# A change to a kernel

A Trainium2 kernel in Tile. Each change is traced through the code before it is run; then its result is given, and at the end why.

## The kernel

This version passes the check below.

~~~python
from contextlib import ExitStack
import concourse.bass as bass
import concourse.tile as tile
from concourse import mybir
from concourse.masks import make_identity
from concourse._compat import with_exitstack
F32 = mybir.dt.float32
AF = mybir.ActivationFunctionType
ALU = mybir.AluOpType
AX = mybir.AxisListType
PSUM = bass.MemoryType.PSUM
DRAM = bass.MemoryType.DRAM
P = 128
TB = 1024
TQ = 256
NP = 7
ADD, SUB = ALU.add, ALU.subtract
SLOT_A = {1: 0, 2: 2, 4: 3, 3: 4, 5: 5, 6: 6, 7: 7}
SLOT_B = {1: 0, 2: 2, 3: 3, 4: 4, 5: 5, 6: 6, 7: 7}
PART_B = {1: 0, 2: 1, 3: 2, 4: 3, 5: 4, 6: 5, 7: 6}
PLAIN_A = {0: 0, 2: 1, 3: 2}
@with_exitstack
def cond_resid_kernel(
    ctx: ExitStack,
    tc: tile.TileContext,
    x: bass.AP,
    type_label: bass.AP,
    cat_ids: bass.AP,
    wi: bass.AP,
    wo: bass.AP,
    swi: bass.AP,
    swo: bass.AP,
    g1: bass.AP,
    g2: bass.AP,
    W: bass.AP,
    bvec: bass.AP,
    out: bass.AP,
):
    nc = tc.nc
    B, S, D = x.shape
    E, _, F = wi.shape
    NCAT = W.shape[0]
    NX = g2.shape[1]
    DC = D // P
    NG = F // P // 4
    NBB = S // TB
    NB = B * NBB
    assert DC == 4 and NG == 4
    const = ctx.enter_context(tc.tile_pool(name="const", bufs=1))
    qp = ctx.enter_context(tc.tile_pool(name="q", bufs=4))
    xp = ctx.enter_context(tc.tile_pool(name="xr", bufs=3))
    wp = ctx.enter_context(tc.tile_pool(name="w", bufs=12))
    snp = ctx.enter_context(tc.tile_pool(name="sn", bufs=6))
    topp = ctx.enter_context(tc.tile_pool(name="top", bufs=6))
    yp = ctx.enter_context(tc.tile_pool(name="y", bufs=1))
    bigp = ctx.enter_context(tc.tile_pool(name="big", bufs=1))
    iop = ctx.enter_context(tc.tile_pool(name="io", bufs=2))
    small = ctx.enter_context(tc.tile_pool(name="small", bufs=1))
    ps = ctx.enter_context(tc.tile_pool(name="ps", bufs=2, space=PSUM))
    dram = ctx.enter_context(tc.tile_pool(name="dram", bufs=1, space=DRAM))
    label, cat = [], []
    def read_ids():
        ids = const.tile([1, 2, B], type_label.dtype, name="ids")
        nc.sync.dma_start(out=ids[:, 0, :], in_=type_label.rearrange("(o b) -> o b", o=1))
        nc.sync.dma_start(out=ids[:, 1, :], in_=cat_ids.rearrange("(o b) -> o b", o=1))
        for b in range(B):
            label.append(nc.sync.value_load(ids[0:1, 0, b : b + 1], min_val=0, max_val=E - 1))
        for b in range(B):
            cat.append(nc.sync.value_load(ids[0:1, 1, b : b + 1], min_val=0, max_val=NCAT - 1))
    ident = const.tile([P, P], F32, name="ident")
    make_identity(nc, ident)
    ones = const.tile([P, P], F32, name="ones")
    nc.vector.memset(ones, 1.0)
    wi_v = wi.rearrange("e (c p) (r f) -> p (e c) r f", p=P, r=4)
    swi_v = swi.rearrange("e (c p) (r f) -> p (e c) r f", p=P, r=4)
    wo_v = wo.rearrange("e (r g p) d -> p (e r) g d", p=P, g=NG)
    swo_v = swo.rearrange("e (r g p) d -> p (e r) g d", p=P, g=NG)
    W_v = W.rearrange("e (c p) d -> p (e c) d", p=P)
    g1_v = g1.rearrange("(k p) d -> p k d", p=P)
    NE = 2 + B
    units = [(e, blk) for e in range(2) for blk in range(NB)]
    units += [(2 + b, b * NBB + t) for b in range(B) for t in range(NBB)]
    ws = {
        (e, kind, part): dram.tile(
            [P, 12 if part == "o" else 16, 512], F32, name=f"ws_{e}_{kind}_{part}"
        )
        for e in range(NE)
        for kind in range(2)
        for part in "ost"
    }
    xr = {blk: dram.tile([P, 16, TQ], F32, name=f"xr_{blk}") for blk in range(NB)}
    xs = {blk: dram.tile([P, NP, NP, TQ], F32, name=f"xs_{blk}") for blk in range(NB)}
    ys = {
        (j, blk): dram.tile([P, DC, TB], F32, name=f"ys_{j}_{blk}")
        for j in range(NX)
        for blk in range(NB)
    }
    def sums_a(eng, pick, put):
        a11, a12, a21, a22 = pick(0, 0), pick(1, 0), pick(0, 1), pick(1, 1)
        for o, i0, i1, op in (
            (put(5), a21, a22, ADD),
            (put(7), a11, a21, SUB),
            (put(6), put(5), a11, SUB),
            (put(3), a12, put(6), SUB),
        ):
            eng.tensor_tensor(o, i0, i1, op)
            yield
    class Prep:
        def __init__(self, e, kind):
            self.e, self.kind = e, kind
            self.todo = list(range(NG))
            self.left = {part: NG for part in "ost"}
            self.p, self.late, self.reading, self.free, self.since = [], [], 0, 0, 0
        def begin(self):
            if not self.todo:
                return
            g = self.todo.pop(0)
            self.since = clock[0]
            e, kind = self.e, self.kind
            t = bigp.tile([P, 2048], F32, tag="raw", bufs=1, name=f"pr_{e}_{kind}_{g}")
            raw = t.rearrange("p (q b d f) -> p q b d f", q=4, b=2, d=2)
            cols = slice(g * P, (g + 1) * P)
            for c in range(DC):
                if kind == 0 and e < 2:
                    src = swi_v[:, e * DC + c, :, cols]
                elif kind == 0:
                    src = wi_v[:, bass.ds(label[e - 2] * DC + c, 1), :, cols]
                    src = src.rearrange("p o r f -> p (o r) f")
                elif e < 2:
                    src = swo_v[:, e * 4 + c, g, :].rearrange("p (r f) -> p r f", r=4)
                else:
                    src = wo_v[:, bass.ds(label[e - 2] * 4 + c, 1), g, :]
                    src = src.rearrange("p o (r f) -> p (o r) f", r=4)
                src = src.rearrange("p (c d) f -> p c d f", c=2)
                a, b = divmod(c, 2)
                for k, q in enumerate((1, 2) if a else (0, 3)):
                    nc.sync.dma_start(out=raw[:, q, b, :, :], in_=src[:, k, :, :])
            place = lambda n: SLOT_A[n] - 4
            quad = {(0, 0): 0, (1, 0): 1, (1, 1): 2, (0, 1): 3}
            own = {}
            def view(part):
                if part not in own:
                    self.flush(1 << 30, part)
                    own[part] = bigp.tile(
                        [P, 1536 if part == "o" else 2048], F32, tag=part, bufs=1,
                        name=f"p{part}_{e}_{kind}_{g}",
                    )
                form = {
                    "s": "p (s b d f) -> p s b d f",
                    "o": "p (q s f) -> p q s f",
                    "t": "p (n s f) -> p n s f",
                }[part]
                return own[part].rearrange(form, s=4, f=P, **({"b": 2} if part == "s" else {}))
            def line(part, pick, put):
                gen = sums_a(nc.gpsimd, pick, put)
                def op(k):
                    next(gen)
                    if part != "t":
                        self.reading -= 1
                        self.free = clock[0] + 3
                    if k == 3:
                        self.late.append((clock[0] + 3, part, g, own[part]))
                return [lambda k=k: op(k) for k in range(4)]
            self.p += line(
                "o", lambda r, c: raw[:, 0:3, r, c, :], lambda n: view("o")[:, :, place(n), :]
            )
            self.p += line(
                "s", lambda r, c: raw[:, quad[r, c]], lambda n: view("s")[:, place(n)]
            )
            self.p += line(
                "t", lambda r, c: view("s")[:, :, r, c], lambda n: view("t")[:, :, place(n)]
            )
            self.reading = 8
        def flush(self, now, only="ost"):
            for job in list(self.late):
                due, part, g, t = job
                if due > now or part not in only:
                    continue
                self.late.remove(job)
                nc.sync.dma_start(
                    out=ws[self.e, self.kind, part][:, :, g * P : (g + 1) * P],
                    in_=t.rearrange("p (n f) -> p n f", f=P),
                )
                self.left[part] -= 1
        def step(self):
            self.flush(clock[0])
            done = self.can()
            if done:
                self.p.pop(0)()
            self.more()
            return done
        def can(self):
            return bool(self.p) and (len(self.p) != 12 or clock[0] >= self.since + 6)
        def more(self):
            if self.reading == 0 and (not self.p or clock[0] >= self.free):
                self.begin()
        def over(self):
            return not (self.todo or self.p or self.late)
        def force(self, part):
            self.more()
            while self.left[part]:
                if self.p:
                    self.p.pop(0)()
                self.more()
                if not self.p:
                    self.flush(1 << 30)
    xraw = {}
    def new_x(n):
        t = [xp.tile([P, 2, 4, TQ], F32, tag="xr", name=f"x_{n}_{a}") for a in range(2)]
        xraw[n] = t
        return t
    def keep_x(n):
        v = xr[units[n][1]].rearrange("p (a c q) f -> p a c q f", a=2, c=2)
        for a in range(2):
            nc.sync.dma_start(out=v[:, a], in_=xraw[n][a])
    def place_x(n, k, pt):
        q, h = divmod(k, 2)
        for a in range(2):
            nc.scalar.activation(
                xraw[n][a][:, :, q, h * P : (h + 1) * P], pt[:, 2 * a : 2 * a + 2, :], AF.Copy
            )
    def load_x(n, lag):
        blk = units[n][1]
        b, t0 = divmod(blk, NBB)
        new_x(n)
        xn = {}
        def fetch(k):
            r0 = t0 * TB + k * P
            xn[k] = iop.tile([P, D], F32, tag="xn", name=f"xn_{blk}_{k}")
            nc.scalar.dma_start(out=xn[k], in_=x[b, r0 : r0 + P, :])
        fetch(0)
        fetch(1)
        for _ in range(lag):
            yield
        for k in range(TB // P):
            pt = ps.tile([P, DC, P], F32, tag="m", name=f"pt_{blk}_{k}")
            for c in range(DC):
                nc.tensor.transpose(pt[:, c, :], xn[k][:, c * P : (c + 1) * P], ident)
            place_x(n, k, pt)
            if k + 2 < TB // P:
                fetch(k + 2)
            yield
        keep_x(n)
    later = []
    def first_x():
        new_x(0)
        half = [
            bigp.tile([P, 4, D], F32, tag=tag, bufs=1, name=f"xn_0_{h}")
            for h, tag in enumerate(("raw", "s"))
        ]
        def load(h, engines):
            src = x[0, h * 512 : (h + 1) * 512, :].rearrange("(k p) d -> p k d", p=P)
            for k, eng in zip((0, 2), engines):
                eng.dma_start(out=half[h][:, k : k + 2, :], in_=src[:, k : k + 2, :])
        load(0, (nc.sync, nc.scalar))
        later.append(lambda: load(1, (nc.sync, nc.sync)))
        for k in range(TB // P):
            h, k4 = divmod(k, 4)
            pt = ps.tile([P, DC, P], F32, tag="m", name=f"pt_0_{k}")
            for c in range(DC):
                nc.tensor.transpose(pt[:, c, :], half[h][:, k4, c * P : (c + 1) * P], ident)
            place_x(0, k, pt)
            if k in (3, 5, 7):
                yield
        keep_x(0)
    def reload_x(n):
        v = xr[units[n][1]].rearrange("p (a c q) f -> p a c q f", a=2, c=2)
        for a, t in enumerate(new_x(n)):
            nc.sync.dma_start(out=t, in_=v[:, a])
    x_ops = {}
    def fetch_parts(n, i):
        t = xp.tile([P, NP, TQ], F32, tag="xr", name=f"xs_{n}_{i}")
        nc.sync.dma_start(out=t, in_=xs[units[n][1]][:, i - 1])
        for k in PART_B:
            x_ops[n, i, k] = t[:, PART_B[k], :]
    def keep_parts(n, i):
        o = xs[units[n][1]][:, i - 1]
        quad, sums = parts_of[n, i]
        nc.sync.dma_start(out=o[:, 0, :], in_=quad[:, 0, 0, :])
        nc.sync.dma_start(out=o[:, 1:3, :], in_=quad[:, 1, :, :])
        nc.sync.dma_start(out=o[:, 3:7, :], in_=sums)
    parts_of = {}
    def x_sums(n):
        v = [t.rearrange("p b (c d) f -> p b c d f", c=2) for t in xraw[n]]
        b11, b12, b21, b22 = (v[r][:, :, c] for r in range(2) for c in range(2))
        new = lambda k: topp.tile([P, 4, TQ], F32, tag="top", name=f"x{k}_{n}")
        def outer(o, i0, i1):
            for b in range(2):
                nc.gpsimd.tensor_tensor(o[:, b], i0[:, b], i1[:, b], SUB)
                yield
        def inner(i, quad):
            t = new(f"i{i}")
            s = lambda k: t[:, SLOT_B[k] - 4, :]
            pk = lambda r, c: quad[:, r, c, :]
            for k, i0, i1 in (
                (5, pk(0, 1), pk(0, 0)),
                (6, pk(1, 1), s(5)),
                (7, pk(1, 1), pk(0, 1)),
                (4, pk(1, 0), s(6)),
            ):
                x_ops[n, i, k] = s(k)
                nc.gpsimd.tensor_tensor(s(k), i0, i1, SUB)
                yield
            for k, (r, c) in {1: (0, 0), 2: (1, 0), 3: (1, 1)}.items():
                x_ops[n, i, k] = quad[:, r, c, :]
            parts_of[n, i] = (quad, t)
        sq = lambda t: t.rearrange("p (b d) f -> p b d f", b=2)
        yield from inner(1, b11)
        yield "next"
        if n == 0:
            yield from inner(2, b21)
            yield "next"
        t1, t2 = sq(new("t1")), sq(new("t2"))
        yield from outer(t1, b12, b11)
        yield from outer(t2, b22, t1)
        yield from inner(6, t2)
        yield "next"
        if n:
            yield from inner(2, b21)
            yield "next"
        yield from inner(5, t1)
        yield from outer(b12, b22, b12)
        yield "next"
        yield from inner(7, b12)
        yield from outer(b21, b21, t2)
        yield "next"
        yield from inner(4, b21)
        yield "next"
        yield from inner(3, b22)
        yield "next"
    MAKES, LEAVES = range(NB + 1), range(1, NB + 1)
    SEQ_UP = [
        ("x", 1, 0), ("x", 1, 1), ("y", 5, 0), ("y", 5, 1), ("x", 6, 0), ("x", 6, 1),
        ("z", 2, 0), ("x", 7, 0), ("x", 7, 1), ("z", 2, 1), ("x", 4, 0), ("x", 4, 1),
        ("y", 3, 0), ("y", 3, 1),
    ]
    I_UP = lambda n: [1, 6, 2, 5, 7, 4, 3] if n else [1, 2, 6, 5, 7, 4, 3]
    I_DN = [1, 2, 3, 7, 6, 5, 4]
    SNAP = {6: "b", 7: "c"}
    SLOTS_DN = []
    for j, i in enumerate(I_DN):
        head = ("z2", "x6", "y5", "x7")
        if j == 0:
            head = ("x1", "y5", "x6", "z2", "x7")
        elif j == NP - 1:
            head = ("x6", "y5", "x7", "z2")
        SLOTS_DN += [(i, name) for name in head]
        if j + 1 < NP:
            SLOTS_DN.append((I_DN[j + 1], "x1"))
        SLOTS_DN += [(i, "x4"), (i, "y3")]
    K_UP = list(dict.fromkeys(k for _, k, _ in SEQ_UP))
    w_order = []
    for n in range(len(units)):
        w_order += [(n, 0, i, k) for i in I_UP(n) for k in K_UP]
        w_order += [(n, 1, i, int(name[1])) for i, name in SLOTS_DN]
    w_tiles, w_next = {}, [0]
    last_use = {(kind, i): at for at, (n, kind, i, k) in enumerate(w_order) if n == 0}
    clock = [0]
    preps = {}
    def ready(e, kind, part, need):
        if (e, kind) not in preps:
            return e == 0
        prep = preps[e, kind]
        if prep.left[part] and need:
            while prep_bg[0] is not prep:
                for other in "ost":
                    prep_bg[0].force(other)
                prep_bg.pop(0)
            prep.force(part)
        return not prep.left[part]
    def fetch_w(upto):
        while w_next[0] < min(upto, len(w_order)):
            n, kind, i, k = w_order[w_next[0]]
            e = units[n][0]
            si, sk = SLOT_A[i], SLOT_A[k]
            part = ("t" if sk >= 4 else "s") if si >= 4 else "o" if sk >= 4 else None
            if n == 0 and not begin.may(kind, i, k, w_used[0]):
                return
            if part and not ready(e, kind, part, w_next[0] < w_used[0] + 2):
                return
            w_next[0] += 1
            if n == 0 and begin.take(kind, i, k):
                continue
            t = wp.tile([P, NG, P], F32, tag="w", name=f"w_{n}_{kind}_{i}_{k}")
            flat = t.rearrange("p g f -> p (g f)")
            if si >= 4 and sk >= 4:
                nc.sync.dma_start(out=flat, in_=ws[e, kind, "t"][:, (si - 4) * 4 + sk - 4, :])
            elif si >= 4:
                nc.sync.dma_start(out=flat, in_=ws[e, kind, "s"][:, (si - 4) * 4 + sk, :])
            elif sk >= 4:
                nc.sync.dma_start(out=flat, in_=ws[e, kind, "o"][:, PLAIN_A[si] * 4 + sk - 4, :])
            else:
                (a, c), (b, d) = divmod(si, 2), divmod(sk, 2)
                row, col = 2 * a + b, 2 * c + d
                if kind == 0 and e < 2:
                    nc.sync.dma_start(out=flat, in_=swi_v[:, e * DC + row, col, :])
                elif kind == 0:
                    src = wi_v[:, bass.ds(label[e - 2] * DC + row, 1), col, :]
                    nc.sync.dma_start(out=flat, in_=src.rearrange("p o f -> p (o f)"))
                elif e < 2:
                    nc.sync.dma_start(
                        out=t, in_=swo_v[:, e * 4 + row, :, col * P : (col + 1) * P]
                    )
                else:
                    src = wo_v[:, bass.ds(label[e - 2] * 4 + row, 1), :, col * P : (col + 1) * P]
                    nc.sync.dma_start(out=t, in_=src.rearrange("p o g f -> p (o g) f"))
            w_tiles[n, kind, i, k] = t
    class First:
        def __init__(self, y):
            qa = qp.tile([P, 4096], F32, tag="q", name="first_a")
            qs = qp.tile([P, 4096], F32, tag="q", name="first_s")
            yf = y.rearrange("p c q t -> p (c q t)")
            cut = lambda t, h: t[:, h * 2048 : (h + 1) * 2048].rearrange(
                "p (b d f) -> p b d f", b=2, d=2
            )
            self.q = {(0, 1): cut(qa, 0), (0, 2): cut(yf, 0), (0, 4): cut(yf, 1), (0, 0): cut(qa, 1)}
            self.space = {5: cut(qs, 0), 6: cut(qs, 1), 7: self.q[0, 0], 3: self.q[0, 2]}
            self.late = []
            self.made = {}
            self.ahead = self.outer2(2)
            for i, (a, c) in ((1, (0, 0)), (0, (0, 1)), (4, (1, 1)), (2, (1, 0))):
                if i == 2:
                    later.pop()()
                nc.sync.dma_start(
                    out=self.q[0, i], in_=swi_v[:, 2 * a : 2 * a + 2, 2 * c : 2 * c + 2, :]
                )
        def second(self):
            for i, (a, c), tag in ((1, (0, 0), "raw"), (2, (1, 0), "o"), (0, (0, 1), "s"), (4, (1, 1), "t")):
                t = bigp.tile([P, 2048], F32, tag=tag, bufs=1, name=f"second_{i}")
                v = t.rearrange("p (b g d f) -> p b d g f", b=2, g=NG, d=2)
                self.q[1, i] = v
                for b in range(2):
                    nc.sync.dma_start(
                        out=t[:, b * 1024 : (b + 1) * 1024].rearrange("p (g f) -> p g f", g=NG),
                        in_=swo_v[:, 2 * a + b, :, c * 256 : (c + 1) * 256],
                    )
            t = xp.tile([P, 2048], F32, tag="xr", name="second_5")
            self.space2 = t.rearrange("p (b g d f) -> p b d g f", b=2, g=NG, d=2)
        def flush(self, keep=0):
            while len(self.late) > keep:
                o, t = self.late.pop(0)
                nc.sync.dma_start(out=o, in_=t)
        def sum_of(self, eng, kind, i, o, x0, x1, op):
            for b, d in ((0, 0), (1, 0), (0, 1), (1, 1)) if kind else ((0, slice(0, 2)), (1, slice(0, 2))):
                eng.tensor_tensor(o[:, b, d], x0[:, b, d], x1[:, b, d], op)
                yield
            self.q[kind, i] = o
            si = (SLOT_A[i] - 4) * 4
            for b in range(2) if kind else ():
                for d in range(2):
                    to = ws[0, kind, "s"][:, si + 2 * b + d, :].rearrange("p (g f) -> p g f", g=NG)
                    self.late.append((to, o[:, b, d]))
            if not kind:
                self.late.append(
                    (ws[0, kind, "s"][:, si : si + 4, :], o.rearrange("p b d f -> p (b d) f"))
                )
        def outer(self, which):
            q = {i: v for (kind, i), v in self.q.items() if kind == 0}
            for i in which:
                x0, x1, op = {
                    5: (q[0], q[4], ADD),
                    6: (q.get(5), q[1], SUB),
                    7: (q[1], q[0], SUB),
                    3: (q[2], q.get(6), SUB),
                }[i]
                for _ in self.sum_of(nc.vector, 0, i, self.space[i], x0, x1, op):
                    pass
                q[i] = self.q[0, i]
        def outer2(self, i):
            q = lambda k: self.q[1, k]
            make = lambda *args: self.sum_of(nc.gpsimd, 1, *args)
            if i == 2:
                yield from make(5, self.space2, q(0), q(4), ADD)
                yield from make(6, q(0), q(5), q(1), SUB)
            elif i == 3:
                yield from make(3, q(1), q(2), q(6), SUB)
            elif i == 7:
                yield from make(7, q(2), q(4), q(6), SUB)
        def may(self, kind, i, k, used):
            after = {(1, 3, 1): 1, (1, 7, 1): 2}.get((kind, i, k))
            return after is None or used > last_use[1, after]
        def take(self, kind, i, k):
            if kind == 1 and (i, k) in ((3, 1), (7, 1)):
                for _ in self.outer2(i):
                    pass
            quad = self.q[kind, i]
            blk = {n: quad[:, r, c] for n, (r, c) in
                   {1: (0, 0), 2: (1, 0), 0: (0, 1), 4: (1, 1)}.items()}
            if not kind:
                blk = {n: v.rearrange("p (g f) -> p g f", g=NG) for n, v in blk.items()}
            if k in (1, 2, 4):
                if kind == 1 or i in (1, 2, 5, 6):
                    w_tiles[0, kind, i, k] = blk[k]
                    return True
                self.flush()
                return False
            if k == 6 and (kind, i, 5) not in self.made:
                self.make(kind, i, 5, blk)
            if (kind, i, k) not in self.made:
                self.make(kind, i, k, blk)
            w_tiles[0, kind, i, k] = self.made[kind, i, k]
            return True
        def make(self, kind, i, k, blk):
            t = wp.tile([P, NG, P], F32, tag="w", name=f"w_0_{kind}_{i}_{k}")
            self.made[kind, i, k] = t
            x0, x1, op = {
                5: lambda: (blk[0], blk[4], ADD),
                6: lambda: (self.made[kind, i, 5], blk[1], SUB),
                7: lambda: (blk[1], blk[0], SUB),
                3: lambda: (blk[2], self.made[kind, i, 6], SUB),
            }[k]()
            eng = nc.gpsimd if kind == 1 or i in (4, 3) else nc.vector
            eng.tensor_tensor(t, x0, x1, op)
            self.flush(3 if kind else 1)
            si, sk = SLOT_A[i], SLOT_A[k] - 4
            if si < 4:
                o = ws[0, kind, "o"][:, PLAIN_A[si] * 4 + sk, :]
            else:
                o = ws[0, kind, "t"][:, (si - 4) * 4 + sk, :]
            self.late.append((o, t.rearrange("p g f -> p (g f)")))
    w_used = [0]
    def used_w():
        w_used[0] += 1
        fetch_w(w_used[0] + 12)
    prep_bg, other_bg = [], []
    def step(bg):
        while bg:
            try:
                next(bg[0][1])
                return
            except StopIteration:
                bg.pop(0)
    def prep_step():
        done = prep_bg[0].step()
        if prep_bg[0].over():
            prep_bg.pop(0)
        return done
    pace = [0.0]
    def prep_paced(rate):
        clock[0] += 1
        if prep_bg:
            prep_bg[0].flush(clock[0])
        pace[0] = min(pace[0] + rate, 4.0) if prep_bg else 0.0
        while prep_bg and pace[0] >= 1 and prep_step():
            pace[0] -= 1
    PULSES = 64
    pulse = const.tile([1, PULSES], F32, name="pulse")
    seen = const.tile([1, 1], F32, name="seen")
    pulses, debt = [0], [0]
    def prep_run(count):
        if not prep_bg:
            return
        debt[0] = min(debt[0] + count, 4) if count else 0
        most = count + 1
        ready = False
        while prep_bg and debt[0] and most:
            if prep_bg[0].can() and not ready:
                k = pulses[0] % PULSES
                pulses[0] += 1
                mark = pulse[:, k : k + 1]
                nc.vector.memset(mark, 0.0)
                nc.gpsimd.tensor_tensor(seen, mark, mark, ADD)
                ready = True
            if not prep_step():
                break
            debt[0] -= 1
            most -= 1
    def advance(gen, count=None):
        while count is None or count > 0:
            mark = next(gen, "next")
            if mark:
                return True
            if count is not None:
                count -= 1
        return False
    INNER = {11: (0, 0), 12: (0, 1), 21: (1, 0), 22: (1, 1)}
    def qtile(n, name):
        return qp.tile([P, 4096], F32, tag="q", name=f"{name}_{n}")
    def blk_of(t, cc):
        r, q = INNER[cc]
        o = (r * 2 + q) * 1024
        return t[:, o : o + 1024].rearrange("p (g t) -> p g t", g=NG)
    def quad_of(y, q):
        m1, n1 = INNER[q]
        v = y[:, 2 * m1 : 2 * m1 + 2, 2 * n1 : 2 * n1 + 2, :]
        return v.rearrange("p m q t -> p m (q t)")
    def make_tops(n, H, i, quad, tops, y=None):
        def b(cc):
            v = blk_of(H[quad], cc)
            return v if y is None else v.rearrange("p (a b) t -> p a (b t)", a=2)
        def new(k):
            if y is None:
                t = topp.tile([P, NG, TQ], F32, tag="top", name=f"t_{n}_{i}_{k}")
                tops[i, k] = [t[:, g, :] for g in range(NG)]
                return t
            v = quad_of(y, {5: 21, 6: 12, 7: 22, 4: 11}[k])
            tops[i, k] = [v[:, g // 2, g % 2 * TQ : (g % 2 + 1) * TQ] for g in range(NG)]
            return v
        t1 = new(5)
        nc.vector.tensor_tensor(t1, b(12), b(11), SUB)
        yield
        t2 = new(6)
        nc.vector.tensor_tensor(t2, b(22), t1, SUB)
        yield
        nc.vector.tensor_tensor(new(7), b(22), b(12), SUB)
        yield
        nc.vector.tensor_tensor(new(4), b(21), t2, SUB)
        yield
    def up(n, xg, tops, y):
        O = {}
        plan = {
            1: ("store", 11, None),
            6: ("acc", 21, 11 if n else 21),
            2: ("acc", 11, 11),
            5: ("store", 22, None),
            7: ("acc", 21, 21),
            4: ("acc", 21, 21),
            3: ("acc", 12, 12),
        }
        final = {2: 11, 4: 21, 3: 12}
        tg = iter(())
        for j, i in enumerate(I_UP(n)):
            mode, dst, src = plan[i]
            store = mode == "store"
            if dst not in O:
                O[dst] = qtile(n, f"h{dst}")
            if i == 5:
                O[12] = qtile(n, "h12")
            if n == 0 and i == 1:
                O[21] = qtile(n, "h21")
            half = lambda q, cc, d: blk_of(O[q], cc)[:, 2 * d : 2 * d + 2, :]
            bank, sn, seed = {}, {}, {}
            def relu(q, cc):
                v = blk_of(O[q], cc)
                nc.scalar.activation(v, v, AF.Relu)
            def wide(q, cc):
                o = blk_of(O[q], cc)
                nc.vector.tensor_tensor(o, blk_of(O[22], cc), blk_of(O[21], cc), ADD)
                if q == 22:
                    relu(22, cc)
            wides = {
                5: {11: (12, 11), 12: (12, 22), 13: (12, 21)},
                7: {1: (12, 12), 11: (22, 11), 13: (22, 22)},
                4: {1: (22, 21), 11: (22, 12)},
            }.get(i, {})
            done = False
            if i == (5 if n else 3):
                tg = make_tops(n, O, 1, 11, tops, y)
            top_at = {5: (2, 5), 3: (1, 11)}.get(i, ()) if n else (1, 3, 11, 13)
            for s, (bk, k, d) in enumerate(SEQ_UP):
                first = (bk, k) in (("x", 1), ("y", 5))
                if first:
                    bank[bk, d] = ps.tile(
                        [P, 2, TQ], F32, tag=bk, name=f"u{bk}_{n}_{i}_{d}"
                    )
                p = bank[bk, d]
                wt = w_tiles[n, 0, i, k]
                for g in range(2):
                    nc.tensor.matmul(
                        p[:, g, :],
                        lhsT=wt[:, 2 * d + g, :],
                        rhs=x_ops[n, i, k],
                        start=first and g == 0,
                        stop=True,
                        skip_group_check=True,
                    )
                if all(kk != k for _, kk, _ in SEQ_UP[s + 1 :]):
                    used_w()
                if k == 1:
                    z = bank["z", d] = ps.tile(
                        [P, 2, TQ], F32, tag="z", name=f"uz_{n}_{i}_{d}"
                    )
                    if store:
                        nc.scalar.activation(z, p, AF.Copy)
                    else:
                        nc.vector.tensor_tensor(z, p, half(src, 11, d), ADD)
                elif bk == "x" and k in SNAP:
                    t = snp.tile([P, 2, TQ], F32, tag="sn", name=f"us_{n}_{i}_{k}_{d}")
                    if store:
                        nc.scalar.activation(t, p, AF.Copy)
                    else:
                        nc.vector.tensor_tensor(
                            t, p, half(src, 12 if k == 6 else 22, d), ADD
                        )
                    sn[SNAP[k], d] = t
                    if k == 7:
                        nc.vector.tensor_tensor(
                            half(dst, 22, d), bank["y", d], t, ADD
                        )
                        if d == 1 and i in final:
                            relu(dst, 22)
                elif bk == "z":
                    nc.scalar.activation(
                        half(dst, 11, d), p, AF.Relu if i in final else AF.Copy
                    )
                elif k == 4:
                    if store:
                        nc.scalar.activation(half(dst, 21, d), p, AF.Copy)
                    else:
                        nc.vector.tensor_tensor(
                            half(dst, 21, d), p, half(src, 21, d), ADD
                        )
                    if d == 1 and i in final:
                        relu(dst, 21)
                elif k == 3:
                    nc.vector.tensor_tensor(half(dst, 12, d), p, sn["b", d], ADD)
                    if d == 1 and i in final:
                        relu(dst, 12)
                if s in wides:
                    wide(*wides[s])
                if n == 0 and i == 2:
                    for cc in {1: (11, 22), 2: (21,), 3: (12,)}.get(s, ()):
                        nc.scalar.activation(blk_of(O[21], cc), blk_of(O[11], cc), AF.Copy)
                if n == 0:
                    begin.outer({(2, 2): (7,), (6, 2): (3,)}.get((i, s), ()))
                    if (i, s) == (2, 2):
                        begin.second()
                    elif i in (5, 7) and s in (2, 5, 8, 11):
                        next(begin.ahead, None)
                    elif (i, s) == (4, 1):
                        for _ in begin.ahead:
                            pass
                if xg and j < 6 and not done and (
                    s >= 7 if i in (7, 4) else s % 2 == 0 or j == 0
                ):
                    done = advance(xg, 1)
                if s in top_at:
                    next(tg, None)
                prep_paced(RATE_UP[j])
                if n or j or s >= 4:
                    step(other_bg)
                if s == 4 and n not in MAKES and j + 2 < NP:
                    fetch_parts(n, I_UP(n)[j + 2])
            if xg and j < 6 and not done:
                advance(xg)
            if n in LEAVES:
                keep_parts(n, i)
        for _ in tg:
            pass
        return O
    def down(n, H, tops, y, prepare):
        e, blk = units[n]
        plan = {
            1: ("store", 21, None),
            2: ("acc", 11, 21),
            3: ("store", 12, None),
            7: ("store", 22, None),
            6: ("acc", 21, 21),
            5: ("store", 22, None),
            4: ("acc", 21, 21),
        }
        quad = {1: 11, 2: 21, 3: 22, 7: 12, 6: 22, 5: 11, 4: 21}
        bank, sn = {}, {}
        def yb(q, cc):
            (m1, n1), (m2, n2) = INNER[q], INNER[cc]
            return y[:, 2 * m1 + m2, 2 * n1 + n2, :]
        def outer_sum(o, i0, i1, blocks=(11, 12, 22, 21)):
            for cc in blocks:
                bl = lambda q: blk_of(H[q], cc)
                nc.vector.tensor_tensor(bl(o), bl(i0), bl(i1), SUB)
                yield
        def y_sums(m2, *pairs):
            for q, r in pairs:
                o = quad_of(y, q)[:, m2, :]
                nc.vector.tensor_tensor(o, o, quad_of(y, r)[:, m2, :], ADD)
        def chain(*gens):
            for g in gens:
                yield from g
        def operand(i, k):
            if k in (1, 2, 3):
                v = blk_of(H[quad[i]], {1: 11, 2: 21, 3: 22}[k])
                return [v[:, g, :] for g in range(NG)]
            return tops[i, k]
        def slot(i, name):
            mode, dst, src = plan[i]
            store = mode == "store"
            bk, k = name[0], int(name[1])
            first = name in ("x1", "y5")
            if first:
                bank[i, bk] = ps.tile([P, TQ], F32, tag=bk, name=f"d{bk}_{n}_{i}")
            p = bank[i, bk]
            wt = w_tiles[n, 1, i, k]
            op = operand(i, k)
            for g in range(NG):
                nc.tensor.matmul(
                    p,
                    lhsT=wt[:, g, :],
                    rhs=op[g],
                    start=first and g == 0,
                    stop=True,
                    skip_group_check=True,
                )
            used_w()
            if k == 1:
                z = bank[i, "z"] = ps.tile([P, TQ], F32, tag="z", name=f"dz_{n}_{i}")
                if store:
                    nc.scalar.activation(z, p, AF.Copy)
                else:
                    nc.vector.tensor_tensor(z, p, yb(src, 11), ADD)
            elif bk == "x" and k in SNAP:
                t = sn[i, SNAP[k]] = snp.tile(
                    [P, TQ], F32, tag="sn", name=f"ds_{n}_{i}_{k}"
                )
                if store:
                    nc.scalar.activation(t, p, AF.Copy)
                else:
                    nc.vector.tensor_tensor(t, p, yb(src, 12 if k == 6 else 22), ADD)
                if k == 7:
                    nc.vector.tensor_tensor(yb(dst, 22), bank[i, "y"], t, ADD)
            elif bk == "z":
                nc.scalar.activation(yb(dst, 11), p, AF.Copy)
            elif k == 4:
                if store:
                    nc.scalar.activation(yb(dst, 21), p, AF.Copy)
                else:
                    nc.vector.tensor_tensor(yb(dst, 21), p, yb(src, 21), ADD)
            elif k == 3:
                nc.vector.tensor_tensor(yb(dst, 12), p, sn[i, "b"], ADD)
        tp = lambda i: make_tops(n, H, i, quad[i], tops)
        def mix(*gens):
            for g in gens:
                next(g, None)
                yield
        t1 = lambda *cc: outer_sum(11, 12, 11, cc)
        t2 = lambda *cc: outer_sum(22, 22, 11, cc)
        t3 = lambda *cc: outer_sum(12, 22, 12, cc)
        t4 = lambda *cc: outer_sum(21, 21, 22, cc)
        def seventh():
            t = tp(7)
            return mix(t, t, t, t3(21), t, t2(11), t2(12))
        def sixth():
            t = tp(6)
            return mix(t, t2(22), t, t, t2(21), t)
        jobs = {
            1: lambda: chain(tp(2), t1(11, 12, 21)),
            2: lambda: chain(t1(22), tp(3), t3(11, 12, 22)),
            3: seventh,
            7: sixth,
            6: lambda: chain(tp(5), t4(11, 12, 22, 21)),
            5: lambda: tp(4),
            4: lambda: iter(()),
        }
        sums = {5: ((12, 21), (21, 22)), 4: ((12, 22), (22, 21))}
        at, second = {}, {}
        for i in I_DN:
            own = [s for s, (ii, name) in enumerate(SLOTS_DN) if ii == i and name != "x1"]
            at[min(own)] = i
            second[min(own) + 2] = i
        at[0] = at.pop(1)
        job = iter(())
        for s, (i, name) in enumerate(SLOTS_DN):
            if s in at:
                for _ in job:
                    pass
                job = jobs[at[s]]()
                y_sums(0, *sums.get(at[s], ()))
            elif s in second:
                y_sums(1, *sums.get(second[s], ()))
            slot(i, name)
            next(job, None)
            if name == "z2" and i != 1:
                next(job, None)
            prepare(s)
            prep_paced(0.0)
            prep_run(RUN_DN.get((i, name), 0))
            step(other_bg)
        for _ in job:
            pass
        if n + 1 == len(units):
            return
        slot_y = 0 if e >= 2 else e + 1
        yf = y.rearrange("p c q t -> p c (q t)")
        if blk % NBB == 0:
            nc.vector.tensor_copy(gin[blk // NBB][:, slot_y, :], yf[:, :, 0])
        nc.sync.dma_start(out=ys[slot_y, blk], in_=yf)
    gin = [const.tile([P, NX, DC], F32, name=f"gin_{b}") for b in range(B)]
    gates = {}
    def gate(b, lag):
        g1t = [bigp.tile([P, 4, D], F32, tag=t, bufs=1, name=f"g1{t}_{b}") for t in ("raw", "o", "t")]
        for j in range(NX):
            nc.sync.dma_start(out=g1t[j], in_=g1_v[:, j * DC : (j + 1) * DC, :])
        g2b = bigp.tile([P, D, NX], F32, tag="s", bufs=1, name=f"g2b_{b}")
        nc.sync.dma_start(out=g2b, in_=g2.rearrange("(o d) n -> o d n", o=1).to_broadcast([P, D, NX]))
        for _ in range(lag):
            yield
        hid = small.tile([P, D], F32, tag="hid", name=f"hid_{b}")
        for k in range(NX * DC):
            j, c = divmod(k, DC)
            col = gin[b][:, j, c : c + 1]
            if k == 0:
                nc.vector.tensor_scalar(hid, g1t[j][:, c, :], col, None, ALU.mult)
            else:
                nc.vector.scalar_tensor_tensor(hid, g1t[j][:, c, :], col, hid, ALU.mult, ADD)
            yield
        for _ in range(3):
            yield
        pg = ps.tile([P, D], F32, tag="m", name=f"pg_{b}")
        nc.tensor.matmul(pg, lhsT=ones, rhs=hid, start=True, stop=True)
        yield
        act = bigp.tile([P, D], F32, tag="raw", bufs=1, name=f"act_{b}")
        nc.scalar.activation(act, pg, AF.Relu)
        yield
        prod = bigp.tile([P, NX, D], F32, tag="o", bufs=1, name=f"prod_{b}")
        for j in range(NX):
            nc.vector.tensor_tensor(prod[:, j, :], act, g2b[:, :, j], ALU.mult)
            yield
        logit = small.tile([P, NX], F32, tag="logit", name=f"logit_{b}")
        nc.vector.tensor_reduce(logit, prod, AX.X, ALU.add)
        mx = small.tile([P, 1], F32, tag="mx", name=f"mx_{b}")
        nc.vector.tensor_reduce(mx, logit, AX.X, ALU.max)
        nc.vector.tensor_scalar(logit, logit, mx, None, ALU.subtract)
        ex = small.tile([P, NX], F32, tag="ex", name=f"ex_{b}")
        nc.scalar.activation(ex, logit, AF.Exp)
        yield
        sm = small.tile([P, 1], F32, tag="sm", name=f"sm_{b}")
        nc.vector.tensor_reduce(sm, ex, AX.X, ALU.add)
        rs = small.tile([P, 1], F32, tag="rs", name=f"rs_{b}")
        nc.vector.reciprocal(rs, sm)
        g = small.tile([P, NX], F32, tag="g", name=f"g_{b}", bufs=2)
        nc.vector.tensor_scalar(g, ex, rs, None, ALU.mult)
        gates[b] = g
        yield
    NT = TB // P
    def layer1_weights(blk, lag, also=None):
        b = blk // NBB
        brow = small.tile([1, D], F32, tag="brow", name=f"brow_{blk}")
        nc.sync.dma_start(out=brow, in_=bvec[bass.ds(cat[b], 1), :])
        w1 = bigp.tile([P, DC, D], F32, tag="s", bufs=1, name=f"w1_{blk}")
        nc.sync.dma_start(out=w1, in_=W_v[:, bass.ds(cat[b] * DC, DC), :])
        bias = small.tile([P, D], F32, tag="bias", name=f"bias_{blk}")
        for k in range(lag):
            yield
            if k == 5 and also:
                also()
        for c in range(DC):
            v = w1[:, c, c * P : (c + 1) * P]
            nc.vector.tensor_tensor(v, v, ident, ADD)
        yield
        pb = ps.tile([P, D], F32, tag="m", name=f"pb_{blk}")
        nc.tensor.matmul(pb, lhsT=ones[0:1, :], rhs=brow, start=True, stop=True)
        nc.vector.tensor_copy(bias, pb)
        l1[blk] = (w1, bias)
        yield
    l1, po = {}, {}
    def layer1_mm(blk, t, mixed):
        po[t] = ps.tile([P, D], F32, tag="m", name=f"po_{blk}_{t}")
        for c in range(DC):
            nc.tensor.matmul(
                po[t], lhsT=mixed[c], rhs=l1[blk][0][:, c, :],
                start=(c == 0), stop=(c == DC - 1),
            )
    def layer1_put(blk, t):
        b, t0 = divmod(blk, NBB)
        o = iop.tile([P, D], F32, tag="xn", name=f"o_{blk}_{t}")
        nc.vector.tensor_tensor(o, po[t], l1[blk][1], ADD)
        r0 = t0 * TB + t * P
        nc.sync.dma_start(out=out[b, r0 : r0 + P, :], in_=o)
    def layer1(blk, lag):
        b = blk // NBB
        mixed = {}
        xv = xr[blk].rearrange("p (c q) t -> p c q t", c=DC)
        def fetch(t):
            m = bigp.tile(
                [P, 4, DC, P], F32, tag=("raw", "o", "t")[t % 3], bufs=1, name=f"mix_{blk}_{t}"
            )
            q, h = divmod(t, 2)
            nc.sync.dma_start(out=m[:, 3, :, :], in_=xv[:, :, q, h * P : (h + 1) * P])
            for j in range(NX):
                nc.sync.dma_start(
                    out=m[:, j, :, :], in_=ys[j, blk][:, :, t * P : (t + 1) * P]
                )
            mixed[t] = m
        def mix(t):
            m = mixed[t]
            for j in range(NX):
                nc.scalar.activation(
                    m[:, j, :, :], m[:, j, :, :], AF.Copy, scale=gates[b][:, j : j + 1]
                )
            yield
            for j in range(NX):
                nc.gpsimd.tensor_tensor(m[:, 3, :, :], m[:, 3, :, :], m[:, j, :, :], ADD)
                yield
        yield from layer1_weights(blk, lag, lambda: (fetch(0), fetch(1)))
        yield from mix(0)
        for t in range(NT):
            if t + 2 < NT:
                fetch(t + 2)
            if t + 1 < NT:
                yield from mix(t + 1)
            layer1_mm(blk, t, [mixed[t][:, 3, c, :] for c in range(DC)])
            yield
            yield
            layer1_put(blk, t)
            yield
    acc = {}
    def premix(blk, lag):
        b = blk // NBB
        acc["t"] = [xp.tile([P, 2, TB], F32, tag="xr", name=f"acc_{a}") for a in range(2)]
        src = xr[blk].rearrange("p (a c q) t -> p a c (q t)", a=2, c=2)
        for a in range(2):
            nc.sync.dma_start(out=acc["t"][a], in_=src[:, a])
        parts = [(j, h) for j in range(1, NX) for h in range(2)]
        got = {}
        def fetch(k):
            j, h = parts[k]
            got[k] = bigp.tile(
                [P, DC, 512], F32, tag=("raw", "o", "t")[k % 3], bufs=1, name=f"pm_{k}"
            )
            nc.sync.dma_start(out=got[k], in_=ys[j, blk][:, :, h * 512 : (h + 1) * 512])
        for k in range(3):
            fetch(k)
        yield from layer1_weights(blk, lag)
        for k, (j, h) in enumerate(parts):
            for c in range(DC):
                o = acc["t"][c // 2][:, c % 2, h * 512 : (h + 1) * 512]
                nc.vector.scalar_tensor_tensor(
                    o, got[k][:, c, :], gates[b][:, j : j + 1], o, ALU.mult, ADD
                )
                yield
            if k == 0:
                fetch(3)
    def last_mix(blk, y, t):
        b = blk // NBB
        yf = y.rearrange("p c q t -> p c (q t)")
        for a in range(2):
            o = acc["t"][a][:, :, t * P : (t + 1) * P]
            nc.vector.scalar_tensor_tensor(
                o, yf[:, 2 * a : 2 * a + 2, t * P : (t + 1) * P], gates[b][:, 0:1], o, ALU.mult, ADD
            )
    LAST = [4, 5, 6, 7, 0, 1, 2, 3]
    def last_layer1(blk, y):
        for j, t in enumerate(LAST):
            layer1_mm(blk, t, [acc["t"][c // 2][:, c % 2, t * P : (t + 1) * P] for c in range(DC)])
            if j + 2 < NT:
                last_mix(blk, y, LAST[j + 2])
            layer1_put(blk, t)
    RATE_UP = [0.36, 0.36, 0.36, 0.36, 0.24, 0.24, 0.36]
    RUN_DN = {(7, "x6"): 2, (4, "x6"): 2, (4, "y5"): 2}
    with tc.manual_schedule():
        zero = small.tile([1, 512], F32, tag="brow", name="zero")
        nc.vector.memset(zero, 0.0)
        for k in range(2):
            pz = ps.tile([P, 512], F32, tag="z", name=f"prime_{k}")
            nc.tensor.matmul(pz, lhsT=ones[0:1, :], rhs=zero, start=True, stop=True)
        y = yp.tile([P, DC, 4, TQ], F32, tag="y", name="y_0")
        x_rest = first_x()
        next(x_rest)
        begin = First(y)
        read_ids()
        xg = x_sums(0)
        advance(xg)
        fetch_w(7)
        begin.outer((5, 6))
        fetch_w(12)
        other_bg.append(("x0", x_rest))
        for n, (e, blk) in enumerate(units):
            if n == 0:
                for e0, k0 in [(e0, k0) for e0 in range(1, NE) for k0 in range(2)]:
                    preps[e0, k0] = Prep(e0, k0)
            tops = {}
            if n:
                y = yp.tile([P, DC, 4, TQ], F32, tag="y", name=f"y_{n}")
            H = up(n, xg, tops, y)
            coming = {}
            def prepare(s, n=n, y=y):
                m = n + 1
                if n == 0 and s == 30:
                    preps[1, 0].begin()
                elif n == 0 and s == len(SLOTS_DN) - 1:
                    begin.flush()
                    prep_bg.extend(preps.values())
                if m == len(units):
                    if s == 0:
                        other_bg.append(("pre", premix(units[n][1], 10)))
                    elif s == len(SLOTS_DN) - 2:
                        while other_bg:
                            step(other_bg)
                        for t in LAST[:2]:
                            last_mix(units[n][1], y, t)
                    return
                if m in MAKES:
                    if s == 0:
                        if m < NB:
                            coming["x"] = load_x(m, 2)
                        else:
                            reload_x(m)
                    if s % 2 == 0:
                        next(coming.get("x", iter(())), None)
                    if s == 44:
                        for _ in coming.get("x", ()):
                            pass
                        coming["s"] = x_sums(m)
                    if s >= 44 and "r" not in coming and advance(coming["s"], 1):
                        coming["r"] = True
                elif s in (30, 38):
                    fetch_parts(m, I_UP(m)[(s - 30) // 8])
            down(n, H, tops, y, prepare)
            if n + 1 < len(units):
                xg = coming.get("s")
                if xg and "r" not in coming:
                    advance(xg)
            if e >= 2:
                b = e - 2
                while prep_bg:
                    for part in "ost":
                        prep_bg[0].force(part)
                    prep_bg.pop(0)
                if blk % NBB == 0:
                    other_bg.append((f"g{b}", gate(b, 8)))
                if n + 1 < len(units):
                    other_bg.append((f"l{blk}", layer1(blk, 14)))
        while other_bg:
            step(other_bg)
        last_layer1(blk, y)
_INS = [
    'x', 'itok_B_0_2', 'itok_B_0_63', 'L0_cond_wi', 'L0_cond_wo', 'L0_cond_swi',
    'L0_cond_swo', 'L0_cond_g1', 'L0_cond_g2', 'L1_cond_W', 'L1_cond_b',
]
def kernel(**inputs):
    import numpy as _np
    import concourse.bacc as _bacc
    import concourse.tile as _tile
    from concourse.bass_utils import run_bass_kernel_spmd as _run
    nc = _bacc.Bacc("TRN2", target_bir_lowering=False, num_devices=1)
    arrays, args = {}, []
    for name in _INS:
        a = _np.ascontiguousarray(inputs[name])
        arrays[f"in_{name}_dram"] = a
        args.append(
            nc.dram_tensor(
                f"in_{name}_dram", a.shape, mybir.dt.from_np(a.dtype), kind="ExternalInput"
            ).ap()
        )
    out = nc.dram_tensor("out_0_dram", inputs['x'].shape, F32, kind="ExternalOutput").ap()
    with _tile.TileContext(nc) as tc:
        cond_resid_kernel(tc, *args, out)
    r = _run(nc, [arrays], core_ids=[0])
    return r.results[0]["out_0_dram"]
~~~

## The check

Each version is built for the chip and then run in the instruction-level simulator with its race detector on. The run must end, and the outputs must be finite and agree with the reference within bounds. A version can fail by a data race, a semaphore race, a deadlock, NaN or inf, wrong values, a read of memory that it has not written, or a refusal by the build. The simulator fills memory that was never written with NaN and refuses most reads of bytes that still belong to an earlier tile. Tile gives a tile its slot at its first write; tiles of one tag take their slots in the order in which the code first writes them, while other ready work may be reordered; a deadlock over slots is found when the kernel is built.

## Change 1, to the kernel above

~~~diff
--- before.py
+++ after.py
@@ -105,6 +105,9 @@
         ):
             eng.tensor_tensor(o, i0, i1, op)
             yield
+    idle = const.tile([P, 512], F32, name="idle")
+    def rest(count):
+        nc.gpsimd.memset(idle[:, :count], 0.0)
     class Prep:
         def __init__(self, e, kind):
             self.e, self.kind = e, kind
@@ -155,6 +158,7 @@
                 gen = sums_a(nc.gpsimd, pick, put)
                 def op(k):
                     next(gen)
+                    rest(512)
                     if part != "t":
                         self.reading -= 1
                         self.free = clock[0] + 3
@@ -287,6 +291,7 @@
         def outer(o, i0, i1):
             for b in range(2):
                 nc.gpsimd.tensor_tensor(o[:, b], i0[:, b], i1[:, b], SUB)
+                rest(64)
                 yield
         def inner(i, quad):
             t = new(f"i{i}")
@@ -300,6 +305,7 @@
             ):
                 x_ops[n, i, k] = s(k)
                 nc.gpsimd.tensor_tensor(s(k), i0, i1, SUB)
+                rest(64)
                 yield
             for k, (r, c) in {1: (0, 0), 2: (1, 0), 3: (1, 1)}.items():
                 x_ops[n, i, k] = quad[:, r, c, :]
@@ -726,7 +732,7 @@
                     done = advance(xg, 1)
                 if s in top_at:
                     next(tg, None)
-                prep_paced(RATE_UP[j])
+                prep_paced((RATE_UP if n not in MAKES else RATE_X)[j])
                 if n or j or s >= 4:
                     step(other_bg)
                 if s == 4 and n not in MAKES and j + 2 < NP:
@@ -1035,6 +1041,7 @@
                 last_mix(blk, y, LAST[j + 2])
             layer1_put(blk, t)
     RATE_UP = [0.36, 0.36, 0.36, 0.36, 0.24, 0.24, 0.36]
+    RATE_X = [0.0, 0.36, 0.42, 0.42, 0.36, 0.36, 0.42]
     RUN_DN = {(7, "x6"): 2, (4, "x6"): 2, (4, "y5"): 2}
     with tc.manual_schedule():
         zero = small.tile([1, 512], F32, tag="brow", name="zero")
~~~

### Trace

1. The diff, hunk by hunk.
   - Hunk 1: new tile `idle = const.tile([P, 512], F32, name="idle")` in the `const` pool (bufs=1), and `rest(count)`, a GpSimd memset of `idle[:, :count]`.
   - Hunk 2: `rest(512)` after each Prep sum in `op(k)`.
   - Hunks 3 and 4: `rest(64)` after each subtraction in `outer` and `inner` of `x_sums`.
   - Hunk 5: in `up`, the pace is `RATE_UP` or `RATE_X`, indexed by j.
   - Hunk 6: the list `RATE_X`, seven floats.

2. Operand legality of `rest`. The memset writes fp32 zeros into SBUF on 128 partitions, 512 or 64 columns, inside a 512-column tile. GpSimd can write SBUF, and PSUM is not involved. Nothing reads `idle`, so no unwritten byte is consumed. Legal.

3. Do repeated memsets of one tile race? Every writer of `idle` is on GpSimd. Core k serves partitions 16k to 16k+15 of each instruction, so a given partition is always written by the same core, and Tile tracks the write-after-write. The neighbouring sums touch `raw`, `o`, `s`, `t`, `top` and `xr` tiles only. No value changes.

4. Does `op` change its bookkeeping? `next(gen)` runs first and emits the sum, then `rest(512)`, then `self.reading -= 1`. In `outer` and `inner`, `rest(64)` stands between the subtraction and its `yield`, so the number of yields is the same and `advance` counts as before. `self.reading` still falls from 8 to 0 over the `o` and `s` lines. Closed by the unchanged yields.

5. Can the new pace break a deadline? j runs 0 to 6 and `RATE_X` has 7 entries. With n in MAKES at j=0 the rate is 0.0, so `pace` takes no increase, while `clock[0] += 1` and the flush still happen. Middle trip, j=3: 0.42 per slot against 0.36. Last, j=6: 0.42. Over 14 slots each, the sums are 14 × 2.34 = 32.8 and 14 × 2.40 = 33.6, little apart. If a stored part is late, `fetch_w` calls `ready(..., need)`, and with need true `prep.force(part)` issues the rest before the load is emitted. At n=0 `prep_bg` is empty during `up`, so the rate has no effect. `RATE_X` is assigned before the `manual_schedule` block calls `up`. No missing producer follows.

6. Does `idle` fit? D = 4·128 = 512 and F = 2048 by the assert; `SLOT`-style code uses NX = 3 (`"raw", "o", "t"` for g1). Bytes per partition:
   - q: 4 × 4096 × 4 = 65536.
   - xr: 3 × 8192 = 24576 (the largest is 2·4·256 or 2·1024 floats).
   - w: 12 × 2048 = 24576.
   - sn: 6 × 2048 = 12288.
   - top: 6 × 4096 = 24576.
   - y: 16384.
   - big: raw, o, s and t at 8192 each (the largest are 2048 floats for raw, s, t and the `mix` tile for o) = 32768.
   - io: 2 × 2048 = 4096.
   - small: hid, brow and bias 6144, plus logit, mx, ex, sm, rs and two g at 32 bytes each, 224; 6368.
   The sum is 211168.

7. const before the change: ident 512, ones 512, pulse 256, `seen` 32, `ids` 32, and each `gin_b` 48 padded to 64. That is 1344 + 64·B. B is not printed; with B = 2 it is 1472, and the total is 212640.

8. The limit. The Trainium skill's SBUF page gives 224 KiB active less 16 KiB of DMA-descriptor scratch, about 208 KiB, which is 212992 bytes. The old kernel has 352 bytes left at B = 2, which agrees with its passing. The new tile is 512 × 4 = 2048 bytes, making 214688, which is 1696 bytes over.

9. Can anything give the space back? At the smallest B, 1, the new total is 214624, still above. Without any padding of small tiles, a few hundred bytes come off, not 1696. All pools are entered on one `ExitStack` and stay open together, so no pool's space is reused by another. The bufs=1 `const` pool gives `idle` a slot of its own name, beside `ident` and `ones`. The suspicion does not close.

10. Weighing. The memsets and the pace are harmless as ordering and values. The space overrun precedes any execution and does not depend on the schedule. The build is expected to refuse the kernel for lack of SBUF; the residual doubt is the exact usable size, which the skill gives as approximate.

Verdict before the run: the build refuses it (chance of passing: 12 in 100).

### Result

The version was refused by the build.

~~~text
ValueError: Not enough space for pool "small" with 6.21875 kb per partition, max_allocated=0 in MemoryType.SB. There was 4.40625 kb per partition left
  Pool allocated at kernel.py:58
  line 1143, in kernel: cond_resid_kernel(tc, *args, out)
~~~

## Trying a fix

Step 8 found this overrun. Pool "small" asks 6.21875 kb, step 6's 6368 bytes, and 4.40625 kb is left: short by 1856 bytes, against step 8's 1696. `idle` takes 2048. A repair must free 1856; `hid` and `bias` never live together.

~~~diff
--- before.py
+++ after.py
@@ -890,5 +890,5 @@
         for _ in range(lag):
             yield
-        hid = small.tile([P, D], F32, tag="hid", name=f"hid_{b}")
+        hid = small.tile([P, D], F32, tag="bias", name=f"hid_{b}")
         for k in range(NX * DC):
             j, c = divmod(k, DC)
~~~

Sharing one 2048-byte slot brings "small" to 4.21875 kb, under 4.40625, with 192 bytes spare. `other_bg` runs `gate` and `layer1` or `premix` to the end one after another, so `hid` is last read by its matmul before `bias` is written, and each later `hid` follows the last `layer1_put`. The new waits point backwards only. The smaller risk is a fault in the pace or memsets that the refusal hid. Chance of passing: 91 in 100.

The patched version passed the check.

The run confirms that the build accepts the layout and that the pace and the memsets pass together; neither was tested alone, and the patched version was not run on a chip. The patch cures the overrun. `idle`, `rest` and `RATE_X` stay whole. Only 192 bytes stay free, so the next tile here needs the same count.

## Why change 1 failed

The rule behind the message: every SBUF pool held open by the one `ExitStack` must find its bytes in a partition, beside all the other SBUF pools. Before the change a margin of 192 bytes protected the kernel, and `small`, entered last among the SBUF pools, still fitted.

The build refuses this version, so no program exists and nothing reaches a chip.

The trace in hindsight. The forecast was right. Steps 6 to 9 decided it; the 6368 bytes of step 6 for `small` are exactly what the message asks.

Step 5 is false: "14 × 2.34 = 32.8 and 14 × 2.40 = 33.6". `RATE_UP` sums to 2.28, giving 31.92, and `RATE_X` sums to 2.34, giving 32.76; neither list sums to 2.40.

Steps 7 and 8 took B = 2, which is not printed, and an approximate limit: "352 bytes left" and "1696 bytes over" are 192 and 1856 by the message, and step 9 carries the 1696 on. The message does not show which of the assumed terms holds the 160 bytes of difference. The patched version's pass bears out that space was the fault.

To carry over. When a change adds a tile to a pool that stays open beside nearly full SBUF pools, add up every pool in bytes per partition, because here a 2048-byte scratch tile met a margin of 192.
